# A change to a kernel

A Trainium2 kernel in Tile. Each change is traced through the code before it is run; then its result is given, and at the end why.

## The inputs

The reference program's inputs, by name, type and shape:

~~~text
L0_attn_x: float32 [2, 1024, 512]
L0_attn_Wq: float32 [512, 512]
L0_attn_bq: float32 [512]
L0_attn_Wk: float32 [128, 512]
L0_attn_bk: float32 [128]
L0_attn_Wv: float32 [128, 512]
L0_attn_bv: float32 [128]
L0_attn_Wo: float32 [512, 512]
L0_attn_bo: float32 [512]
L0_ffn_gate_w: float32 [1408, 512]
L0_ffn_up_w: float32 [1408, 512]
L0_ffn_down_w: float32 [512, 1408]
L0_ffn_gate_s: float32 [1408]
L0_ffn_up_s: float32 [1408]
L0_ffn_down_s: float32 [512]
~~~

## The kernel

This version passes the check below.

~~~python
import math
import concourse.bass as bass
import concourse.tile as tile
from concourse import mybir
from concourse.masks import make_identity
F32 = mybir.dt.float32
F32R = mybir.dt.float32r
AF = mybir.ActivationFunctionType
ALU = mybir.AluOpType
AX = mybir.AxisListType
PSUM = bass.MemoryType.PSUM
DRAM = bass.MemoryType.DRAM
P = 128
B, T, D = 2, 1024, 512
HQ, HKV, HD = 32, 8, 16
G = HQ // HKV
E = 32
INTER = 1408
NT = T // P
NC = D // P
NF = INTER // P
W = D + 2 * HKV * HD
QK = D + HKV * HD
KV = D + HKV * HD
HALF = 512
NH = T // HALF
TH = HALF // P
SCALE = 1.0 / math.sqrt(HD)
EPS = 1e-5
UNITS = [(b, qh, g) for b in range(B) for qh in range(NH) for g in range(HKV)]
US = NT
STEPS = len(UNITS) * US
QS = HKV * US
LEAD = 11
def attn_ffn_kernel(tc, x, wqkv, bqkv, wo, bo, rope, wg, wu, wd, gs, us, ds, out):
    nc = tc.nc
    def pool(name, bufs=1, **kw):
        return tc.alloc_tile_pool(name=name, bufs=bufs, **kw)
    base = pool("base")
    dram = pool("dram", space=DRAM)
    dram2 = pool("dram2", 2, space=DRAM)
    ap1 = pool("ap1")
    ap2 = pool("ap2", 2)
    ap3 = pool("ap3", 3)
    ap4 = pool("ap4", 4)
    wp = pool("wp", side="right")
    qp1 = pool("qp1", side="right")
    qp2 = pool("qp2", 2, side="right")
    qp4 = pool("qp4", 4, side="right")
    ps_q = pool("ps_q", 4, space=PSUM)
    ps_a0 = pool("ps_a0", 4, space=PSUM)
    psf = [(ps_q, "pf")]
    def bank(name, shape=(P, HALF)):
        p, tag = psf[0]
        return p.tile(list(shape), F32, tag=tag, name=name)
    ident = base.tile([P, P], F32, name="ident")
    make_identity(nc, ident)
    wqkv_sb = qp1.tile([P, NC, W], F32, name="wqkv_sb")
    bcol = qp1.tile([P, QK // P], F32, name="bcol")
    bv_sb = qp1.tile([P, W - KV], F32, name="bv_sb")
    rope_sb = qp1.tile([P, NT, 2, HD], F32, name="rope_sb")
    XS = {}
    def load_x(b, t):
        if b == 0:
            if t % TH == 0:
                XS["first"] = ap2.tile([P, TH, D], F32, tag="prob", name="xs0")
            XS[b, t] = XS["first"][:, t % TH, :]
        else:
            XS[b, t] = qp4.tile([P, D], F32, tag="xs", name="xs")
        nc.sync.dma_start(out=XS[b, t], in_=x[b, t * P : (t + 1) * P, :])
    def load_wqkv(n0, n1):
        nc.sync.dma_start(out=wqkv_sb[:, :, n0:n1], in_=wqkv[:, :, n0:n1])
    nc.sync.dma_start(out=rope_sb, in_=rope)
    for t in range(TH):
        load_x(0, t)
    for t in range(TH, NT):
        load_x(0, t)
    load_wqkv(D, KV)
    nc.sync.dma_start(out=bcol, in_=bqkv[:, 0:QK].rearrange("o (m p) -> p (o m)", p=P))
    load_wqkv(0, P)
    load_wqkv(KV, W)
    nc.sync.dma_start(out=bv_sb, in_=bqkv[:, KV:W].to_broadcast([P, W - KV]))
    load_wqkv(P, D)
    wo_sb = base.tile([P, NC, D], F32, name="wo_sb")
    bo_sb = base.tile([P, D], F32, name="bo_sb")
    dsb = base.tile([P, D], F32, name="dsb")
    gst = base.tile([P, NF], F32, name="gst")
    ust = base.tile([P, NF], F32, name="ust")
    gs2 = base.tile([P, NF], F32, name="gs2")
    mhalf = base.tile([P, 1], F32, name="mhalf")
    nc.gpsimd.memset(mhalf, -0.5)
    wg_sb = wp.tile([P, NC, INTER], F32, name="wg_sb")
    wu_sb = wp.tile([P, NC, INTER], F32, name="wu_sb")
    def load_weights():
        for c in range(NC):
            nc.sync.dma_start(out=wg_sb[:, c, :], in_=wg[:, c, :])
            nc.sync.dma_start(out=wu_sb[:, c, :], in_=wu[:, c, :])
        nc.sync.dma_start(out=wo_sb, in_=wo)
        nc.sync.dma_start(out=bo_sb, in_=bo.to_broadcast([P, D]))
        nc.sync.dma_start(out=dsb, in_=ds.to_broadcast([P, D]))
        nc.sync.dma_start(out=gst, in_=gs)
        nc.sync.dma_start(out=ust, in_=us)
        nc.gpsimd.tensor_scalar(gs2, gst, 0.5, None, ALU.mult)
    qT, kT = [], []
    for b in range(B):
        qT_b = dram.tile([NH, 2, 2 * D, HALF], F32, name=f"qT{b}")
        kT_b = dram.tile([2 * HKV * HD, T], F32, name=f"kT{b}")
        qT.append(qT_b)
        kT.append(kT_b)
    vas, mts = [], []
    for b in range(B):
        va = ap1.tile([P, NT, HKV, HD, 2], F32, name=f"va{b}")
        nc.gpsimd.memset(va, 1.0)
        vas.append(va)
    ones = ap1.tile([P, P], F32R, name="ones")
    nc.gpsimd.memset(ones.bitcast(F32), 1.0)
    for i in range(2):
        mt = ap1.tile([P, HALF], F32R, name=f"mt{i}")
        nc.gpsimd.memset(mt.bitcast(F32), 0.0)
        mts.append(mt)
    later = {}
    now = [0]
    def after(n, f):
        later.setdefault(now[0] + n, []).append(f)
    XT, QB = {}, {}
    swap = [(i ^ (HD // 2)) for i in range(E)]
    cosT = qp1.tile([P, T], F32, name="cosT")
    sinT = qp1.tile([P, T], F32, name="sinT")
    def rope_turn():
        rep = qp1.tile([P, NT * 2, P // HD, HD], F32, name="rep")
        nc.vector.tensor_copy(
            rep,
            rope_sb.rearrange("p t s d -> p (t s) d")
            .unsqueeze(2)
            .to_broadcast([P, NT * 2, P // HD, HD]),
        )
        for i, tab in enumerate((cosT, sinT)):
            for half in range(NH):
                pt = bank("pt")
                for t in range(TH):
                    row = rep[:, (half * TH + t) * 2 + i, :, :]
                    nc.tensor.transpose(
                        pt[:, t * P : (t + 1) * P],
                        row.rearrange("p h d -> p (h d)"),
                        ident,
                    )
                nc.scalar.copy(tab[:, half * HALF : (half + 1) * HALF], pt)
    def x_turn(b, t):
        half = t // TH
        if t % TH == 0:
            XT[b, half] = qp2.tile([P, NC, HALF], F32, tag="xT", name="xT")
        xs = XS.pop((b, t))
        pt = bank("pt", (P, NC, P))
        for c in range(NC):
            nc.tensor.transpose(pt[:, c, :], xs[:, c * P : (c + 1) * P], ident)
        to = XT[b, half][:, :, (t % TH) * P : (t % TH + 1) * P]
        if b == 0 and t % 2:
            nc.vector.tensor_copy(to, pt)
        else:
            nc.scalar.copy(to, pt)
    def qk_block(b, half, m, c0=0, c1=NC, fast=False):
        if c0 == 0:
            QB["p"] = bank("pq")
        pq = QB["p"]
        for c in range(c0, c1):
            nc.tensor.matmul(
                pq,
                wqkv_sb[:, c, m * P : (m + 1) * P],
                XT[b, half][:, c, :],
                start=c == 0,
                stop=c == NC - 1,
            )
        if c1 < NC:
            return
        ns = slice(half * HALF, (half + 1) * HALF)
        q = qp2.tile([P, HALF], F32, tag="q", name="q")
        rot = qp1.tile([P, HALF], F32, tag="rot", name="rot")
        t1 = qp1.tile([P, HALF], F32, tag="t1", name="t1")
        hi = qp2.tile([P, HALF], F32R, tag="hi", name="hi")
        lo = qp2.tile([P, HALF], F32R, tag="lo", name="lo")
        nc.scalar.activation(q, pq, AF.Identity, bias=bcol[:, m : m + 1])
        e = nc.vector if fast else nc.gpsimd
        nc.gpsimd.tensor_tensor(t1, q, cosT[:, ns], ALU.mult)
        def rest():
            nc.vector.stream_shuffle(rot, q, swap)
            e.tensor_tensor(rot, rot, sinT[:, ns], ALU.mult)
            e.tensor_tensor(t1, t1, rot, ALU.add)
            (nc.scalar.copy if fast else nc.gpsimd.tensor_copy)(hi, t1)
            e.tensor_tensor(lo, t1, hi.bitcast(F32), ALU.subtract)
        def store():
            for i, h in enumerate((hi, lo)):
                if m == D // P:
                    nc.sync.dma_start(
                        out=kT[b].rearrange("(p r) n -> p r n", r=2)[:, i, ns], in_=h.bitcast(F32)
                    )
                else:
                    nc.sync.dma_start(
                        out=qT[b][half, i, m * 2 * P : (m + 1) * 2 * P, :].rearrange(
                            "(p r) n -> p r n", r=2
                        ),
                        in_=h.bitcast(F32).unsqueeze(1).to_broadcast([P, 2, HALF]),
                    )
        if fast:
            rest()
            store()
        else:
            after(1, rest)
            after(3, store)
    def v_block(b, half):
        pv = bank("pv", (P, TH, HKV * HD))
        for t in range(TH):
            for c in range(NC):
                nc.tensor.matmul(
                    pv[:, t, :],
                    XT[b, half][:, c, t * P : (t + 1) * P],
                    wqkv_sb[:, c, KV:W],
                    start=c == 0,
                    stop=c == NC - 1,
                )
        nc.vector.tensor_tensor(
            vas[b][:, half * TH : (half + 1) * TH, :, :, 0],
            pv.rearrange("p t (g d) -> p t g d", d=HD),
            bv_sb.rearrange("p (g d) -> p g d", d=HD).unsqueeze(1).to_broadcast([P, TH, HKV, HD]),
            ALU.add,
        )
    KS, QH, QL, MX = {}, {}, {}, {}
    def prep(u):
        b, qh, g = UNITS[u]
        KS[u] = ap3.tile([P, T], F32R, tag="KS", name="KS")
        QH[u] = ap3.tile([P, HALF], F32R, tag="QH", name="QH")
        QL[u] = ap3.tile([P, HALF], F32R, tag="QL", name="QL")
        for j in range(G):
            nc.sync.dma_start(
                out=KS[u][j * E : (j + 1) * E, :].bitcast(F32), in_=kT[b][g * E : (g + 1) * E, :]
            )
        for i, op in enumerate((QH[u], QL[u])):
            nc.sync.dma_start(out=op.bitcast(F32), in_=qT[b][qh, i, g * P : (g + 1) * P, :])
    PA, PB = {}, {}
    def max_pass(n, j, i):
        u, s = divmod(n, US)
        t, half = divmod(s, NH)
        if u not in MX:
            MX[u] = ap2.tile([P, TH, G, NH], F32, tag="mx", name="mx")
        r = slice(j * E, (j + 1) * E)
        if i == 0:
            PA[j] = ps_a[0].tile([P, HALF], F32, tag="pa", name="pa")
        nc.tensor.matmul(
            PA[j],
            (QH, QL)[i][u][r, t * P : (t + 1) * P],
            KS[u][r, half * HALF : (half + 1) * HALF],
            start=i == 0,
            stop=i == 1,
        )
        if i == 1:
            nc.vector.tensor_reduce(MX[u][:, t, j, half : half + 1], PA.pop(j), AX.X, ALU.max)
    def max_rows(u):
        neg = ap2.tile([P, TH, G], F32, tag="neg", name="neg")
        nc.vector.tensor_reduce(neg, MX.pop(u), AX.X, ALU.max, negate=True)
        mm = ap2.tile([P, G, 2, TH], F32R, tag="mm", name="mm")
        hi, lo = (mm[:, :, i, :].rearrange("p j t -> p t j") for i in range(2))
        nc.vector.tensor_copy(hi, neg)
        nc.vector.tensor_tensor(lo, neg, hi.bitcast(F32), ALU.subtract)
        mr = ap2.tile([P, E], F32, tag="mr", name="mr")
        nc.vector.transpose(mr, mm.bitcast(F32).rearrange("p j i t -> p (j i t)"))
        md = dram2.tile([E, P], F32, tag="md", name="md")
        for k in range(P // E):
            nc.sync.dma_start(out=md[:, k * E : (k + 1) * E], in_=mr[k * E : (k + 1) * E, :])
        rows = md.rearrange("(j i t) n -> i j (t n)", j=G, i=2)
        for i in range(2):
            nc.sync.dma_start(out=mts[u % 2][i : P : E, :].bitcast(F32), in_=rows[i])
    def exp_pass(n, j, i, prob):
        u, kc = divmod(n, US)
        r = slice(j * E, (j + 1) * E)
        if i == 0:
            PB[j] = ps_b.tile([P, HALF], F32, tag="pb", name="pb")
        nc.tensor.matmul(
            PB[j],
            ones[r, :] if i == 2 else KS[u][r, kc * P : (kc + 1) * P],
            (QH[u], QL[u], mts[u % 2])[i][r, :],
            start=i == 0,
            stop=i == 2,
        )
        if i == 2:
            nc.scalar.activation(prob[:, j, :], PB.pop(j), AF.Exp, scale=SCALE)
    PV, NUM = {}, {}
    def av(n, prob):
        u, kc = divmod(n, US)
        b, qh, g = UNITS[u]
        if kc == 0:
            PV[u] = ps_v.tile([P, HALF], F32, tag="pv", name="pv")
        for j in range(G):
            nc.tensor.matmul(
                PV[u][j * E : (j + 1) * E, :],
                vas[b][:, kc, g, :, :].rearrange("p d o -> p (d o)"),
                prob[:, j, :],
                start=kc == 0,
                stop=kc == US - 1,
            )
        if kc == US - 1:
            unit_out(u)
    def unit_out(u):
        b, qh, g = UNITS[u]
        q = u // HKV
        o = ap1.tile([P, HALF], F32, tag="o", name="o")
        nc.scalar.copy(o, PV.pop(u))
        if g % 2 == 0:
            NUM[q, g // 2] = ap4.tile([P, HALF], F32, tag="num", name="num")
            NUM["den"] = ap1.tile([P, HALF], F32, tag="den", name="den")
        num, den = NUM[q, g // 2], NUM["den"]
        r0 = (g % 2) * G * HD
        rows = slice(r0, r0 + G * HD)
        nc.sync.dma_start(out=num[rows, :], in_=o[0:P:2, :])
        nc.sync.dma_start(out=den[rows, :], in_=o[1:P:2, :])
        if g % 2:
            for k in range(TH):
                ns = slice(k * P, (k + 1) * P)
                after(k + 1, lambda ns=ns: nc.vector.reciprocal(den[:, ns], den[:, ns]))
            after(TH + 1, lambda: nc.vector.tensor_tensor(num, num, den, ALU.mult))
    XQ, FP = {}, {}
    LASTQ = B * NH - 1
    def load_residual(q, t):
        b, qh = divmod(q, NH)
        XQ[q, t] = fp5.tile([P, D], F32, tag="xq", name="xq")
        r = qh * TH + t
        nc.sync.dma_start(out=XQ[q, t], in_=x[b, r * P : (r + 1) * P, :])
        nc.gpsimd.tensor_tensor(XQ[q, t], XQ[q, t], bo_sb, ALU.add)
    def sums(row):
        st = fp2.tile([P, 6], F32, tag="st", name="st")
        mv = fp2.tile([P, 2], F32, tag="mv", name="mv")
        nc.vector.bn_stats(st, row)
        nc.vector.bn_aggr(mv, st)
        rs = fp2.tile([P, 1], F32, tag="rs", name="rs")
        nc.gpsimd.tensor_scalar(rs, mv[:, 1:2], EPS, None, ALU.add)
        nc.gpsimd.tensor_tensor(rs, rs, mhalf, ALU.pow)
        return mv, rs
    def norm(row, e):
        mv, rs = sums(row)
        e.tensor_scalar(row, row, mv[:, 0:1], rs, ALU.subtract, ALU.mult)
    def project(q, t):
        py = bank("py")
        for c in range(NC):
            nc.tensor.matmul(
                py,
                NUM[q, c][:, t * P : (t + 1) * P],
                wo_sb[:, c, :],
                start=c == 0,
                stop=c == NC - 1,
            )
        if q == LASTQ:
            row = XQ[q, t]
            nc.vector.tensor_tensor(row, py, row, ALU.add)
            mv, rs = sums(row)
            after(
                1,
                lambda: nc.vector.tensor_scalar(
                    row, row, mv[:, 0:1], rs, ALU.subtract, ALU.mult
                ),
            )
            return
        ys = fp1.tile([P, D], F32, tag="ys", name="ys")
        nc.scalar.copy(ys, py)
        def rest():
            nc.vector.tensor_tensor(XQ[q, t], ys, XQ[q, t], ALU.add)
            norm(XQ[q, t], nc.gpsimd)
        after(1, rest)
    def x1_turn(q, t):
        if t == 0:
            FP["x1T"] = fp1.tile([P, NC, HALF], F32, tag="x1T", name="x1T")
        px = bank("px", (P, NC, P))
        for c in range(NC):
            nc.tensor.transpose(px[:, c, :], XQ[q, t][:, c * P : (c + 1) * P], ident)
        nc.scalar.copy(FP["x1T"][:, :, t * P : (t + 1) * P], px)
    def hidden(f, up, c0, c1):
        if c0 == 0:
            FP["p"] = bank("pg")
        p = FP["p"]
        for c in range(c0, c1):
            nc.tensor.matmul(
                p,
                (wu_sb if up else wg_sb)[:, c, f * P : (f + 1) * P],
                FP["x1T"][:, c, :],
                start=c == 0,
                stop=c == NC - 1,
            )
        if c1 < NC:
            return
        if not up:
            if f == 0:
                FP["h"] = fp1.tile([P, NF, HALF], F32, tag="h", name="h")
            th = fp1.tile([P, HALF], F32, tag="th", name="th")
            z = fp1.tile([P, HALF], F32, tag="z", name="z")
            nc.scalar.activation(th, p, AF.Tanh, scale=gs2[:, f : f + 1])
            nc.scalar.mul(z, p, gs2[:, f : f + 1])
            FP["z"] = z
            after(
                1, lambda: nc.vector.scalar_tensor_tensor(z, th, 1.0, z, ALU.add, ALU.mult)
            )
        else:
            pus = fp1.tile([P, HALF], F32, tag="pus", name="pus")
            nc.scalar.mul(pus, p, ust[:, f : f + 1])
            h, z = FP["h"], FP["z"]
            after(1, lambda: nc.gpsimd.tensor_tensor(h[:, f, :], pus, z, ALU.mult))
    def down(q, t, f0, f1):
        if f0 == 0:
            FP["d"] = bank("pd")
        pd = FP["d"]
        h = FP["h"]
        for f in range(f0, f1):
            nc.tensor.matmul(
                pd, h[:, f, t * P : (t + 1) * P], wd_sb[:, f, :], start=f == 0, stop=f == NF - 1
            )
        if f1 < NF:
            return
        ys = fp1.tile([P, D], F32, tag="ys", name="ys")
        if q == LASTQ:
            nc.vector.tensor_tensor(ys, pd, dsb, ALU.mult)
            nc.vector.tensor_tensor(XQ[q, t], ys, XQ[q, t], ALU.add)
            norm(XQ[q, t], nc.vector)
        else:
            nc.scalar.copy(ys, pd)
            nc.gpsimd.tensor_tensor(ys, ys, dsb, ALU.mult)
            nc.gpsimd.tensor_tensor(XQ[q, t], ys, XQ[q, t], ALU.add)
            after(1, lambda: norm(XQ[q, t], nc.gpsimd))
        def store():
            b, qh = divmod(q, NH)
            r = qh * TH + t
            nc.sync.dma_start(out=out[b, r * P : (r + 1) * P, :], in_=XQ.pop((q, t)))
            if q + 1 < B * NH and (q + 1, t) != (LASTQ, TH - 1):
                load_residual(q + 1, t)
        after(1 if q == LASTQ else 5, store)
    def in_two(*block):
        return [lambda c0=c0: qk_block(*block, c0, c0 + 2) for c0 in (0, 2)]
    fill = []
    for half, m in ((0, 2), (0, 3), (1, 0), (1, 1), (1, 2), (1, 3)):
        fill.extend(in_two(0, half, m))
    for half in range(NH):
        for t in range(half * TH, (half + 1) * TH):
            fill.append(lambda t=t: (x_turn(1, t), t + TH < NT and load_x(1, t + TH)))
        for m in (QK // P - 1, *range(QK // P - 1)):
            fill.extend(in_two(1, half, m))
        fill.append(lambda half=half: v_block(1, half))
    fill = [(0, f) for f in fill]
    def quarter(q):
        first = (q + 1) * QS + 6
        fs = [lambda t=t: project(q, t) for t in range(TH)]
        fs += [lambda t=t: x1_turn(q, t) for t in range(TH)]
        for f in range(NF):
            for up in (False, True):
                for c0 in (0, 2):
                    fs.append(lambda a=(f, up, c0, c0 + 2): hidden(*a))
        for t in range(TH):
            for f0, f1 in ((0, 4), (4, 8), (8, NF)):
                fs.append(lambda a=(q, t, f0, f1): down(*a))
        return [(first, f) for f in fs]
    order = tc.manual_schedule()
    order.__enter__()
    for t in range(TH):
        x_turn(0, t)
    rope_turn()
    for t in range(TH, NT):
        x_turn(0, t)
    qk_block(0, 0, D // P, fast=True)
    qk_block(0, 1, D // P, fast=True)
    qk_block(0, 0, 0, fast=True)
    for half in range(NH):
        v_block(0, half)
    prep(0)
    prep(1)
    ps_a = [ps_a0]
    for n in range(LEAD):
        now[0] = n - LEAD
        for a in "0a 1a 0b 1b 2a 3a 2b 3b".split():
            max_pass(n, int(a[0]), "ab".index(a[1]))
        for f in later.pop(now[0], ()):
            f()
        if n % US == US - 1:
            max_rows(n // US)
        if n == 2:
            qk_block(0, 0, 1)
        if n == 7:
            prep(2)
    for t in range(4):
        load_x(1, t)
    for p in (ps_a0, ps_q):
        p.release()
    ps_a[0] = pool("ps_a", 3, space=PSUM)
    ps_b = pool("ps_b", 4, space=PSUM)
    ps_v = pool("ps_v", 1, space=PSUM)
    psf[0] = (ps_a[0], "pa")
    load_weights()
    R1 = "B0a B1a A2a B3a B0b B1b A2b A3a B0c B1c B2a A3b".split()
    R2 = "A0a A1a B2b B3b A0b A1b B2c B3c".split()
    RB = "B0a B1a B2a B3a B0b B1b B2b B3b B0c B1c B2c B3c".split()
    def passes(n, order, prob):
        for s in order:
            j, i = int(s[1]), "abc".index(s[2])
            if s[0] == "B":
                exp_pass(n, j, i, prob)
            else:
                max_pass(n + LEAD, j, i)
    before = None
    for n in range(STEPS):
        now[0] = n
        prob = ap2.tile([P, G, HALF], F32, tag="prob", name="prob")
        both = n + LEAD < STEPS
        passes(n, R1 if both else RB, prob)
        for f in later.pop(n, ()):
            f()
        if fill and fill[0][0] <= n:
            fill.pop(0)[1]()
        if both:
            passes(n, R2, prob)
        if before is not None:
            av(*before)
        before = (n, prob)
        u, s = divmod(n, US)
        if s == US - 1 and u + 3 < len(UNITS):
            prep(u + 3)
        if (n + LEAD) % US == US - 1 and n + LEAD < STEPS:
            max_rows((n + LEAD) // US)
        if n == QS - 12:
            qp4.release()
            qp2.release()
            qp1.release()
            fp1 = pool("fp1", side="right")
            fp2 = pool("fp2", 2, side="right")
            fp5 = pool("fp5", 5, side="right")
            wd_sb = fp1.tile([P, NF, D], F32, name="wd_sb")
            nc.sync.dma_start(out=wd_sb, in_=wd)
            for t in range(TH):
                load_residual(0, t)
            for q in range(B * NH - 1):
                fill.extend(quarter(q))
    av(*before)
    for p in (ps_v, ps_b, ps_a[0]):
        p.release()
    ps_x = pool("ps_x", 8, space=PSUM)
    psf[0] = (ps_x, "px")
    rest = fill[-3:]
    del fill[-3:]
    last = quarter(LASTQ)
    n = STEPS
    while fill or later:
        now[0] = n
        for f in later.pop(n, ()):
            f()
        if fill:
            fill.pop(0)[1]()
        n += 1
    load_residual(LASTQ, TH - 1)
    fill = last[:TH] + rest + last[TH:]
    while fill or later:
        now[0] = n
        for f in later.pop(n, ()):
            f()
        if fill:
            fill.pop(0)[1]()
        n += 1
    order.__exit__(None, None, None)
    for p in (ps_x, fp5, fp2, fp1, wp, ap4, ap3, ap2, ap1, dram2, dram, base):
        p.release()
def _laid_out(i):
    import numpy as np
    def chunks(w):
        wt = np.asarray(w).T
        return np.ascontiguousarray(wt.reshape(-1, P, wt.shape[1]).transpose(1, 0, 2))
    qkv = [np.asarray(i[f"L0_attn_{k}"]) for k in ("Wq", "Wk", "Wv")]
    bias = [np.asarray(i[f"L0_attn_{k}"]) for k in ("bq", "bk", "bv")]
    inv = (1.0 / np.float32(10000.0) ** (np.arange(0, HD, 2, dtype=np.float32) / np.float32(HD))).astype(
        np.float32
    )
    ang = np.arange(T, dtype=np.float32)[:, None] * inv[None, :]
    cos, sin = np.cos(ang), np.sin(ang)
    rope = np.stack([np.concatenate([cos, cos], 1), np.concatenate([-sin, sin], 1)], 1)
    rope = rope.astype(np.float32).reshape(NT, P, 2, HD).transpose(1, 0, 2, 3)
    return {
        "x": np.asarray(i["L0_attn_x"]),
        "wqkv": chunks(np.concatenate(qkv, 0)),
        "bqkv": np.concatenate(bias)[None, :],
        "wo": chunks(i["L0_attn_Wo"]),
        "bo": np.asarray(i["L0_attn_bo"])[None, :],
        "rope": rope,
        "wg": chunks(i["L0_ffn_gate_w"]),
        "wu": chunks(i["L0_ffn_up_w"]),
        "wd": chunks(i["L0_ffn_down_w"]),
        "gs": np.asarray(i["L0_ffn_gate_s"]).reshape(NF, P).T,
        "us": np.asarray(i["L0_ffn_up_s"]).reshape(NF, P).T,
        "ds": np.asarray(i["L0_ffn_down_s"])[None, :],
    }
def kernel(**inputs):
    import numpy as np
    import concourse.bacc as bacc
    from concourse.bass_utils import run_bass_kernel_spmd
    nc = bacc.Bacc("TRN2", target_bir_lowering=False, num_devices=1)
    arrays, args = {}, []
    for name, a in _laid_out(inputs).items():
        a = np.ascontiguousarray(a)
        arrays[f"in_{name}_dram"] = a
        args.append(
            nc.dram_tensor(f"in_{name}_dram", a.shape, mybir.dt.from_np(a.dtype), kind="ExternalInput").ap()
        )
    args.append(nc.dram_tensor("out_0_dram", (B, T, D), F32, kind="ExternalOutput").ap())
    with tile.TileContext(nc) as tc:
        attn_ffn_kernel(tc, *args)
    r = run_bass_kernel_spmd(nc, [arrays], core_ids=[0])
    return r.results[0]["out_0_dram"]
~~~

## The check

Each version is built for the chip and then run in the instruction-level simulator with its race detector on. The run must end, and the outputs must be finite and agree with the reference within bounds. A version can fail by a data race, a semaphore race, a deadlock, NaN or inf, wrong values, a read of memory that it has not written, or a refusal by the build. The simulator fills memory that was never written with NaN and refuses most reads of bytes that still belong to an earlier tile. Tile gives a tile its slot at its first write; tiles of one tag take their slots in the order in which the code first writes them, while other ready work may be reordered; a deadlock over slots is found when the kernel is built.

## Change 1, to the kernel above

~~~diff
--- before.py
+++ after.py
@@ -31,7 +31,7 @@
 US = NT
 STEPS = len(UNITS) * US
 QS = HKV * US
-LEAD = 11
+LEAD = 12
 def attn_ffn_kernel(tc, x, wqkv, bqkv, wo, bo, rope, wg, wu, wd, gs, us, ds, out):
     nc = tc.nc
     def pool(name, bufs=1, **kw):
@@ -243,16 +243,16 @@
             MX[u] = ap2.tile([P, TH, G, NH], F32, tag="mx", name="mx")
         r = slice(j * E, (j + 1) * E)
         if i == 0:
-            PA[j] = ps_a[0].tile([P, HALF], F32, tag="pa", name="pa")
+            PA[n, j] = ps_a[0].tile([P, HALF], F32, tag="pa", name="pa")
         nc.tensor.matmul(
-            PA[j],
+            PA[n, j],
             (QH, QL)[i][u][r, t * P : (t + 1) * P],
             KS[u][r, half * HALF : (half + 1) * HALF],
             start=i == 0,
             stop=i == 1,
         )
         if i == 1:
-            nc.vector.tensor_reduce(MX[u][:, t, j, half : half + 1], PA.pop(j), AX.X, ALU.max)
+            nc.vector.tensor_reduce(MX[u][:, t, j, half : half + 1], PA.pop((n, j)), AX.X, ALU.max)
     def max_rows(u):
         neg = ap2.tile([P, TH, G], F32, tag="neg", name="neg")
         nc.vector.tensor_reduce(neg, MX.pop(u), AX.X, ALU.max, negate=True)
@@ -268,35 +268,39 @@
         rows = md.rearrange("(j i t) n -> i j (t n)", j=G, i=2)
         for i in range(2):
             nc.sync.dma_start(out=mts[u % 2][i : P : E, :].bitcast(F32), in_=rows[i])
-    def exp_pass(n, j, i, prob):
+    def exp_pass(n, j, i, prob, alone=False):
         u, kc = divmod(n, US)
         r = slice(j * E, (j + 1) * E)
         if i == 0:
-            PB[j] = ps_b.tile([P, HALF], F32, tag="pb", name="pb")
+            pa = alone and (j == G - 1) != (n % 2)
+            PB[n, j] = (ps_a[0] if pa else ps_b).tile(
+                [P, HALF], F32, tag="pa" if pa else "pb", name="pb"
+            )
         nc.tensor.matmul(
-            PB[j],
+            PB[n, j],
             ones[r, :] if i == 2 else KS[u][r, kc * P : (kc + 1) * P],
             (QH[u], QL[u], mts[u % 2])[i][r, :],
             start=i == 0,
             stop=i == 2,
         )
         if i == 2:
-            nc.scalar.activation(prob[:, j, :], PB.pop(j), AF.Exp, scale=SCALE)
-    PV, NUM = {}, {}
+            nc.scalar.activation(prob[:, j, :], PB.pop((n, j)), AF.Exp, scale=SCALE)
+    PV, PVN, NUM = {}, {}, {}
     def av(n, prob):
         u, kc = divmod(n, US)
         b, qh, g = UNITS[u]
-        if kc == 0:
+        done = PVN[u] = PVN.get(u, -1) + 1
+        if done == 0:
             PV[u] = ps_v.tile([P, HALF], F32, tag="pv", name="pv")
         for j in range(G):
             nc.tensor.matmul(
                 PV[u][j * E : (j + 1) * E, :],
                 vas[b][:, kc, g, :, :].rearrange("p d o -> p (d o)"),
                 prob[:, j, :],
-                start=kc == 0,
-                stop=kc == US - 1,
-            )
-        if kc == US - 1:
+                start=done == 0,
+                stop=done == US - 1,
+            )
+        if done == US - 1:
             unit_out(u)
     def unit_out(u):
         b, qh, g = UNITS[u]
@@ -314,8 +318,8 @@
         if g % 2:
             for k in range(TH):
                 ns = slice(k * P, (k + 1) * P)
-                after(k + 1, lambda ns=ns: nc.vector.reciprocal(den[:, ns], den[:, ns]))
-            after(TH + 1, lambda: nc.vector.tensor_tensor(num, num, den, ALU.mult))
+                after(min(k + 1, TH - 1), lambda ns=ns: nc.vector.reciprocal(den[:, ns], den[:, ns]))
+            after(TH, lambda: nc.vector.tensor_tensor(num, num, den, ALU.mult))
     XQ, FP = {}, {}
     LASTQ = B * NH - 1
     def load_residual(q, t):
@@ -428,28 +432,27 @@
             if q + 1 < B * NH and (q + 1, t) != (LASTQ, TH - 1):
                 load_residual(q + 1, t)
         after(1 if q == LASTQ else 5, store)
-    def in_two(*block):
-        return [lambda c0=c0: qk_block(*block, c0, c0 + 2) for c0 in (0, 2)]
-    fill = []
-    for half, m in ((0, 2), (0, 3), (1, 0), (1, 1), (1, 2), (1, 3)):
-        fill.extend(in_two(0, half, m))
+    fill = [lambda a=(0, half, m): qk_block(*a) for half, m in ((0, 2), (0, 3))]
+    fill += [lambda m=m: qk_block(0, 1, m) for m in range(QK // P - 1)]
+    def two_turns(t):
+        for i in (t, t + 1):
+            x_turn(1, i)
+            if i + TH < NT:
+                load_x(1, i + TH)
     for half in range(NH):
-        for t in range(half * TH, (half + 1) * TH):
-            fill.append(lambda t=t: (x_turn(1, t), t + TH < NT and load_x(1, t + TH)))
-        for m in (QK // P - 1, *range(QK // P - 1)):
-            fill.extend(in_two(1, half, m))
+        fill += [lambda t=half * TH + i: two_turns(t) for i in (0, 2)]
+        fill += [lambda a=(1, half, m): qk_block(*a) for m in (QK // P - 1, *range(QK // P - 1))]
         fill.append(lambda half=half: v_block(1, half))
     fill = [(0, f) for f in fill]
     def quarter(q):
-        first = (q + 1) * QS + 6
+        first = (q + 1) * QS // 2 + 3
         fs = [lambda t=t: project(q, t) for t in range(TH)]
-        fs += [lambda t=t: x1_turn(q, t) for t in range(TH)]
+        fs += [lambda t=t: (x1_turn(q, t), x1_turn(q, t + 1)) for t in (0, 2)]
         for f in range(NF):
             for up in (False, True):
-                for c0 in (0, 2):
-                    fs.append(lambda a=(f, up, c0, c0 + 2): hidden(*a))
+                fs.append(lambda a=(f, up, 0, NC): hidden(*a))
         for t in range(TH):
-            for f0, f1 in ((0, 4), (4, 8), (8, NF)):
+            for f0, f1 in ((0, 6), (6, NF)):
                 fs.append(lambda a=(q, t, f0, f1): down(*a))
         return [(first, f) for f in fs]
     order = tc.manual_schedule()
@@ -483,42 +486,53 @@
         load_x(1, t)
     for p in (ps_a0, ps_q):
         p.release()
-    ps_a[0] = pool("ps_a", 3, space=PSUM)
-    ps_b = pool("ps_b", 4, space=PSUM)
+    ps_a[0] = pool("ps_a", 4, space=PSUM)
+    ps_b = pool("ps_b", 3, space=PSUM)
     ps_v = pool("ps_v", 1, space=PSUM)
     psf[0] = (ps_a[0], "pa")
     load_weights()
-    R1 = "B0a B1a A2a B3a B0b B1b A2b A3a B0c B1c B2a A3b".split()
-    R2 = "A0a A1a B2b B3b A0b A1b B2c B3c".split()
-    RB = "B0a B1a B2a B3a B0b B1b B2b B3b B0c B1c B2c B3c".split()
-    def passes(n, order, prob):
-        for s in order:
-            j, i = int(s[1]), "abc".index(s[2])
-            if s[0] == "B":
-                exp_pass(n, j, i, prob)
-            else:
-                max_pass(n + LEAD, j, i)
-    before = None
-    for n in range(STEPS):
+    WITH_FILL = """F B0a0 B3a1 A2a0 A1a0 B0b0 B3b1 A2b0 A1b0 B0c0 B3c1 A2a1 B1a0 V0 B1b0 A0a0 A2b1
+        B3a0 B1c0 A0a1 B2a1 B3b0 A0b1 B2b1 B3c0 A1a1 A0b0 B2c1 V1 A3a0 A1b1 B0a1 B2a0 A3b0 B1a1 B0b1
+        B2b0 A3a1 B1b1 B0c1 B2c0 A3b1 B1c1""".split()
+    NO_FILL = """A2a0 A2b0 B0a0 B0b0 B1a0 B0c0 A3a1 A3b1 B1b0 A0a0 B1c0 B2a1 V0 B1a1 B3a0 A0b0 A2a1 B1b1
+        B3b0 A0a1 B2b1 B1c1 B3c0 A0b1 B2c1 V1 B0a1 A1a0 A2b1 B3a1 B0b1 B0c1 B3b1 B2a0 A1b0 B3c1 A1a1
+        B2b0 A3a0 B2c0 A1b1 A3b0""".split()
+    NO_A = """F B0a0 B1a0 B2a0 B3a0 B0b0 B1b0 B2b0 B3b0 B0c0 B1c0 B2c0 B3c0 V0 B0a1 B1a1 B2a1 B3a1 B0b1
+        B1b1 B2b1 B3b1 B0c1 B1c1 B2c1 B3c1 V1""".split()
+    def v_hook(n):
         now[0] = n
-        prob = ap2.tile([P, G, HALF], F32, tag="prob", name="prob")
-        both = n + LEAD < STEPS
-        passes(n, R1 if both else RB, prob)
         for f in later.pop(n, ()):
             f()
-        if fill and fill[0][0] <= n:
-            fill.pop(0)[1]()
-        if both:
-            passes(n, R2, prob)
-        if before is not None:
-            av(*before)
-        before = (n, prob)
-        u, s = divmod(n, US)
+    before = None
+    for c in range(STEPS // 2):
+        probs = {}
+        alone = 2 * c + LEAD >= STEPS
+        has_fill = bool(fill) and fill[0][0] <= c
+        for s in NO_A if alone else WITH_FILL if has_fill else NO_FILL:
+            if s == "F":
+                if has_fill:
+                    fill.pop(0)[1]()
+                continue
+            n = 2 * c + int(s[-1])
+            if s[0] == "V":
+                v_hook(n)
+                if before is not None:
+                    av(n - 2, before[n - 2])
+                continue
+            j, i = int(s[1]), "abc".index(s[2])
+            if s[0] == "A":
+                max_pass(n + LEAD, j, i)
+                continue
+            if n not in probs:
+                probs[n] = ap2.tile([P, G, HALF], F32, tag="prob", name="prob")
+            exp_pass(n, j, i, probs[n], alone)
+        before = probs
+        u, s = divmod(2 * c + 1, US)
         if s == US - 1 and u + 3 < len(UNITS):
             prep(u + 3)
-        if (n + LEAD) % US == US - 1 and n + LEAD < STEPS:
-            max_rows((n + LEAD) // US)
-        if n == QS - 12:
+        if (2 * c + 1 + LEAD) % US == US - 1 and not alone:
+            max_rows((2 * c + 1 + LEAD) // US)
+        if c == QS // 2 - 6:
             qp4.release()
             qp2.release()
             qp1.release()
@@ -531,15 +545,17 @@
                 load_residual(0, t)
             for q in range(B * NH - 1):
                 fill.extend(quarter(q))
-    av(*before)
+    for n, prob in sorted(before.items()):
+        v_hook(n + 2)
+        av(n, prob)
     for p in (ps_v, ps_b, ps_a[0]):
         p.release()
     ps_x = pool("ps_x", 8, space=PSUM)
     psf[0] = (ps_x, "px")
-    rest = fill[-3:]
-    del fill[-3:]
+    rest = fill[-2:]
+    del fill[-2:]
     last = quarter(LASTQ)
-    n = STEPS
+    n = STEPS + 2
     while fill or later:
         now[0] = n
         for f in later.pop(n, ()):
~~~

### Trace

1. The diff, hunk by hunk.
 - `LEAD` goes from 11 to 12.
 - `max_pass` keys `PA` by `(n, j)`. The tag is still `pa`.
 - `exp_pass` keys `PB` by `(n, j)` and may take its bank from `ps_a[0]` when `alone`.
 - `av` counts trips in `PVN` for `start`/`stop`.
 - `unit_out` runs its reciprocals and multiply one step earlier.
 - Fill pieces become larger; `quarter` starts at a pair index.
 - PSUM becomes `ps_a` 4, `ps_b` 3, `ps_v` 1.
 - The main loop handles two steps per trip, from three token lists. `prob` is still `ap2.tile(... tag="prob")`, 2 slots.
 - The tail runs the last two `av` calls; `rest` is 2 pieces.

2. Constants: `UNITS` is 2·2·8 = 32 and `STEPS` = 256, so there are 128 trips. PSUM is 4+3+1 = 8 banks, which is exactly what the Trainium skill gives per partition. The earlier 3+4+1 was also 8.

3. Do the max passes cover every step once? The prologue does 0..11. Trip c does 2c+12 and 2c+13, and `alone` starts at c = 122, so trip 121 does 254 and 255. `max_rows(0)` fires at prologue n = 7. In the loop `(2c+13) % 8 == 7` gives c = 1 for unit 1, c = 5 for unit 2 and c = 121 for unit 31. All covered.

4. Is `mts` overwritten too soon? `max_rows(2)` at c = 5 writes `mts[0]`; unit 0's last exp pass is n = 7, at c = 3. Unit 2 reads at n = 16, c = 8. Nothing clashes.

5. KS slots: `prep(3)` comes at the end of c = 3, after unit 0's exp passes. Its first max pass is n = 24, at c = 6. Three slots suffice.

6. Are q and k ready in DRAM? `qk_block(0,0,1)` is at prologue n = 2, so its store closure runs at key −7, before `prep(2)`; the prologue key for n = 7 is −5. Block (0,0,2) is fill piece 0 (c = 0), and `prep(4)` needs it at c = 7. Half 1 of b = 0 is done by c = 5, and `prep(8)` is at c = 23. Fill has 2+4+2·(2+5+1) = 22 pieces, so it is empty after c = 21, before `qp1.release()` at c = 26. These orders hold.

7. Do `later` keys get skipped? At an F in trip c, `now[0]` is 2c−1 (the last V of the trip before), so `after(1)` gives 2c, popped by V0. At c = 0 `now[0]` is −1 and `after(1)` gives 0, also popped. Each step has one `v_hook`, and the tail calls `v_hook(256)` and `v_hook(257)` before `n = STEPS + 2`. No key is lost.

8. `av` order is n−2 then n−1, rising within a unit, so `done` equals `kc`; `start` and `stop` match the old ones.

9. Now the `prob` slots. Trip c creates prob[2c] and prob[2c+1]. `before` holds prob[2c−2] and prob[2c−1], which occupy both slots. They are read by `av(n - 2, before[n - 2])` at V0 and V1 respectively. So the first write of prob[2c] must follow V0, and the first write of prob[2c+1] must follow V1. Each first write is an `nc.scalar.activation(prob[:, j, :], PB.pop((n, j)), AF.Exp, ...)`. That same activation frees the `pb` bank. Can the matmul stream reach V0 and V1 with 3 `pb` banks?

10. Trip c = 0: both slots are free (the `xs0` tiles were consumed by `x_turn`), `before` is None, nothing waits. It ends with prob[0] and prob[1] live.

11. Trip c = 1 has fill, so `WITH_FILL` is used. `alone` is False, so every exp tile is a `pb`. The TensorE order of openings (token `a`) and closings (token `c`) is:
 - `B0a0` opens bank 1, `B3a1` opens bank 2.
 - `B0c0` closes; its exp writes prob[2], which waits for av(0) at V0.
 - `B3c1` closes; its exp writes prob[3], which waits for av(1) at V1.
 - `B1a0` opens bank 3.
 - `V0` runs av(0). Exp B0/0 now runs and frees bank 1.
 - `B3a0` takes bank 1.
 - `B1c0` closes; its exp stands behind exp B3/1 in the ScalarE queue.
 - `B2a1` needs a fifth `pb` tile. Bank 1 holds B3/0, whose accumulation is not finished. Bank 2 waits for exp B3/1. Bank 3 waits for exp B1/0.
 
12. Can exp B1/0 pass exp B3/1? The Trainium skill (PSUM page) states ScalarE's queue is strict FIFO, and the section is under `tc.manual_schedule()`, entered to keep the written order. So exp B1/0 stays behind exp B3/1, which waits for V1.

13. Can V1 come before `B2a1`? In the list the tokens after it are `B3b0 A0b1 B2b1 B3c0 A1a1 A0b0 B2c1 V1`. The matmuls of av(1) come after `B2a1` on TensorE. The same skill says matmuls start and complete in program order; only weight loads are pulled ahead. The cycle closes: `B2a1` waits for a `pb` bank, that bank waits for exp B3/1, that exp waits for the prob slot held by prob[1], whose reader av(1) stands behind `B2a1`.

14. Is the other slot a way out? prob[2] is first written first and takes the slot of prob[0]; it lives until trip 2. prob[3] can only take prob[1]'s. Under allocation strictly in written order it is worse: even prob[2] asks for a slot before av(0) is written.

15. `NO_FILL` for comparison: before V1 the openings are B0/0, B1/0, B2/1, B1/1, B3/0, with two freed after V0, so exactly 3 are held and no new opening comes before V1. That list fits per-engine order. `NO_A` opens four tiles before V0, one of them (j = 3, n even) in `pa`; it fits too. Only `WITH_FILL` needs a fourth bank.

16. Remaining places: `pa` tiles are freed by VectorE reductions or fill evacuations that do not wait for prob. The enlarged `down` pieces cover f 0..5 and 6..10, all 11. `rest = fill[-2:]` matches two pieces for the last t. The reciprocals end at TH−1 and the multiply follows at TH.

17. Weighing: no unordered access or missing write was found. The slot cycle at c = 1 is certain if each engine keeps the written order; only a scheduler that moved av(1) ahead, or let a later exp pass, would escape it. How freely `manual_schedule` reorders is not printed, but its name and use point to written order. The forecast is a deadlock over the `prob` and `pb` slots, likely reported while the kernel is built.

Verdict before the run: it deadlocks (chance of passing: 12 in 100).

### Result

The version deadlocked.

~~~text
DeadlockException: Deadlock detected!
Tile prob_708 (needed by I-724, InstActivation from kernel.py::287) is waiting for a slot of tag 'prob' (without tag= or offset=, a tile's tag is its name) of pool 'ap2' (bufs=2); all of that tag's slots are held by prob_617, prob_705.
Tile pb_752 (needed by I-753, InstMatmult from kernel.py::279) is waiting for a slot of tag 'pb' (without tag= or offset=, a tile's tag is its name) of pool 'ps_b' (bufs=3); all of that tag's slots are held by pb_709, pb_727, pb_746.
If the tiles on a line above must be live at the same time, raise bufs= for their tag or give some of them another tag.
  line 619, in kernel: with tile.TileContext(nc) as tc:
~~~

## Trying a fix

Steps 11 to 13 found it: prob_708 is prob[3], waiting behind prob_617 (prob[1]); pb_752 is `B2a1`, blocked by pb_709, pb_727, pb_746 (B3/1, B1/0, B3/0). V1 must precede `B2a1`. Separately, 36 pieces per `quarter` overrun its 32 trips, likely causing another slot cycle.

~~~diff
--- before.py
+++ after.py
@@ -453,6 +453,5 @@
                 fs.append(lambda a=(f, up, 0, NC): hidden(*a))
         for t in range(TH):
-            for f0, f1 in ((0, 6), (6, NF)):
-                fs.append(lambda a=(q, t, f0, f1): down(*a))
+            fs.append(lambda a=(q, t, 0, NF): down(*a))
         return [(first, f) for f in fs]
     order = tc.manual_schedule()
@@ -493,5 +492,5 @@
     load_weights()
     WITH_FILL = """F B0a0 B3a1 A2a0 A1a0 B0b0 B3b1 A2b0 A1b0 B0c0 B3c1 A2a1 B1a0 V0 B1b0 A0a0 A2b1
-        B3a0 B1c0 A0a1 B2a1 B3b0 A0b1 B2b1 B3c0 A1a1 A0b0 B2c1 V1 A3a0 A1b1 B0a1 B2a0 A3b0 B1a1 B0b1
+        B3a0 B1c0 A0a1 V1 B2a1 B3b0 A0b1 B2b1 B3c0 A1a1 A0b0 B2c1 A3a0 A1b1 B0a1 B2a0 A3b0 B1a1 B0b1
         B2b0 A3a1 B1b1 B0c1 B2c0 A3b1 B1c1""".split()
     NO_FILL = """A2a0 A2b0 B0a0 B0b0 B1a0 B0c0 A3a1 A3b1 B1b0 A0a0 B1c0 B2a1 V0 B1a1 B3a0 A0b0 A2a1 B1b1
@@ -553,6 +552,6 @@
     ps_x = pool("ps_x", 8, space=PSUM)
     psf[0] = (ps_x, "px")
-    rest = fill[-2:]
-    del fill[-2:]
+    rest = fill[-1:]
+    del fill[-1:]
     last = quarter(LASTQ)
     n = STEPS + 2
~~~

With V1 first, B3/1 frees its bank for `B2a1`. With 36 pieces, `project(1, 3)` falls in trip 74, while unit 16's `num` copy blocks the sync queue from trip 68, ahead of the `mts` rows needed in trip 72. Whole `down` pieces give 4+2+22+4 = 32, moving that project to trip 70; `rest` becomes one piece. SBUF and PSUM totals stay unchanged. An unseen slot cycle or a tail ordering slip remains the main risk. Chance of passing: 80 in 100.

The patched version passed the check.

The run confirms that the three edits together pass; it was not made on a chip. Moving `V1` cures the cycle. It writes the `av` and the closures of `V1` ahead of the eight tokens from `B2a1` to `B2c1`, and takes no work out. "V1 must precede `B2a1`" is too strong: closing `B3c1` after `V1` would also break it. The merged `down`, which gives up the change's split in two, was not tested alone, so its slot cycle is unproven.

## Why change 1 failed

The deciding rule: no bank opening written before an `av` may depend on an exp that waits for the slot this `av` frees. It comes from the message, the token order under `tc.manual_schedule()` and the Trainium skill (ScalarE FIFO, matmuls in program order). Before the change each step wrote one `prob`, and the `av` that read the tile of two steps earlier was already written, so no exp waited for a later `av`.

On a chip. The build stops while the instructions are being ordered, so no program exists and nothing reaches a chip.

The trace in hindsight. The forecast was right; steps 11 to 13 decided it.

Step 16 is false where it says "`pa` tiles are freed by VectorE reductions or fill evacuations that do not wait for prob". In `alone` trips (c from 122) `exp_pass` also puts exp tiles in `ps_a[0]`: j = 3 on even steps, j = 0, 1, 2 on odd ones. Their reader is an Exp that writes `prob`.

Step 1 is false where it says that `unit_out` runs its reciprocals one step earlier: with `min(k + 1, TH - 1)` the first three stay at 1, 2 and 3, and only the last one and the multiply move. This has no part in the fault.

Steps 12 and 17 took it that each engine keeps its written order under `manual_schedule`; the failing build fits this. Step 14's stricter alternative falls away, since `prob_705` did get a slot.

To carry over. When a change interleaves steps under a fixed order or cuts a PSUM tag's slots, walk each token list with both tags' slots: no tile opening placed before the release of an output slot may need a bank whose evacuation, or an earlier one in the same engine's queue, waits for that release.
